# A change to a kernel

A Trainium2 kernel in raw Bass. Each change is traced through the code before it is run; then its result is given, and at the end why.

## The inputs

From the reference program:

~~~python
kernel_name = 'mk_adaln_d1_jaxref_r8_e18a4b'
~~~

The reference program's inputs, by name, type and shape:

~~~text
L0_attn_x: float32 [2, 1024, 256]
L0_attn_Wq: float32 [256, 256]
L0_attn_Wk: float32 [256, 256]
L0_attn_Wv: float32 [256, 256]
L0_attn_Wg1: float32 [256, 16]
L0_attn_Wg2: float32 [16, 256]
L0_attn_bg2: float32 [256]
L0_attn_Wgate: float32 [256, 256]
L0_attn_norm_w: float32 [16]
L0_attn_Wo: float32 [256, 256]
L0_ffn_gate_w: float32 [8, 256]
L0_ffn_expert_fc1: float32 [8, 176, 256]
L0_ffn_expert_fc2: float32 [8, 176, 256]
L0_ffn_expert_proj: float32 [8, 256, 176]
L0_ffn_shared_fc1: float32 [704, 256]
L0_ffn_shared_fc2: float32 [704, 256]
L0_ffn_shared_proj: float32 [256, 704]
L0_ffn_shared_gate_w: float32 [1, 256]
L0_c: float32 [2, 256]
L0_wmod: float32 [256, 1536]
~~~

## The kernel

This version passes the check below. Parts that the changes do not touch are left out, as marked.

~~~python
from contextlib import ExitStack
import concourse.bass as bass
# ... lines 3 to 8 stand in the diff
AX_X = mybir.AxisListType.X
P = 128
BATCH, SEQ, HID = 2, 1024, 256
HEADS, HEAD = 16, 16
CHUNK = 64
# ... lines 14 to 16 left out
NE, TOPK, FE, FS = 8, 2, 176, 704
TOK = BATCH * SEQ
KC = HID // P
NTILE = TOK // P
BLK = 512
NBLK = TOK // BLK
BPB = SEQ // BLK
TPB = BLK // P
CPB = BLK // CHUNK
NPAIR = P // 32
# ... lines 27 to 29 left out
EGRP = 8
# ... lines 31 to 35 left out
XPAIRS = EGRP // 2
ESTRIDE = TOK + P
SPARE = ESLOTS - TOPK * TOK // P
XS_ROWS = NE * ESTRIDE + SPARE * P
NTH = NTILE // 2
HX = HID + 7
NOWHERE = 1 << 20
TRAIN = 8
X_TOK, X_W0, X_BATCH, X_TURN, X_DW, X_NONE, X_EXP = range(HID, HX)
# ... lines 45 to 54 left out
def unit_order():
    units = [(("MODC", 0, 0), 2), (("XT", 0, 0), BANKS["XT", 0]), (("XT", 0, 1), BANKS["XT", 1])]
    ring = [2]
    def put(kind, blk, j):
        own = FIRST_BANKS if blk == 0 and kind in "VKQ" else {}
        units.append(((kind, blk, j), own.get((kind, j), BANKS[kind, j])))
# ... lines 61 to 63 left out
    def part(kind, blk, i):
        turn(*([("SD", blk, 0), ("SD", blk, 1)] if kind == "D" else [("SA", blk, i)] + [("SB", blk, i)][:i < FTS - 1]))
    def fill(s, place):
        for kind, blk, i in FILL.get((s, place), ()):
            part(kind, blk, i)
# ... lines 69 to 73 left out
    for s in range(NBLK):
# ... lines 75 to 91 left out
        for kind, j in (("KT", 0), ("KT", 1)):
            put(kind, s, j)
# ... lines 94 to 119 left out
    for f in range(EARLY_UP, FTS):
        units += [((kind, NBLK - 1, f), TAIL_BANKS[f][n]) for n, kind in enumerate(("SA", "SB")[:1 + (f < FTS - 1)])]
    units += [(("SD", NBLK - 1, n), n) for n in range(2)]
    return units
SHARED_PARTS = [(kind, blk, i) for blk in range(NBLK - 1)
                for kind, n in (("U", FTS), ("D", 1)) for i in range(n)]
# ... lines 126 to 137 left out
def free_dims(ap, dims):
    return bass.AP(ap.tensor, ap.offset, [list(ap.ap[0])] + [list(d) for d in dims])
def adaln_moe(nc, x, cT, wmod, wq, wk, wv, wg1, wg2, bg2, wgate, norm_w, wo,
              router, e_up, e_down, s_up, s_down, out):
    with ExitStack() as ctx:
        def sb(name, shape, dt=F32):
            return ctx.enter_context(nc.sbuf_tensor(name, shape, dt))
        def ps(name, shape):
# ... lines 146 to 152 stand in the diff
        at_ps = [ps(f"at_ps{j}", [P, 512]) for j in range(NPAIR)]
        o_ps = [ps("o_even", [P, 512]), ps("o_odd", [P, 512])]
# ... lines 155 to 161 stand in the diff
        lr_bias = sb("lr_bias", [P, 1])
        za = sb("za", [P, KC, BLK])
        h2T_of = [h2T[:, 0, :, :], h2T[:, 1, :, :], za[:, :, :], hT[:, :, :]]
        ktok = xn2[:, :, :].rearrange("p t (g c) -> p t g c", g=KC)
        gate_pair = sb("gate_pair", [P, 2, KC, BLK])
# ... lines 167 to 182 left out
        vpad_odd = part(2 * KC * NPAIR * 64).rearrange("p (t r w) -> p t r w", t=2, r=KC * NPAIR)
        wmod_sb = hs[:, :, :].rearrange("p f n -> p (f n)").rearrange("p (k n) -> p k n", k=KC)
        yin = arena[:, 0:NBLK * TOPK * TPB * HID].rearrange("p (q k t c) -> p q k t c", q=NBLK, k=TOPK, t=TPB)
        taken[0] = 0
        eup = part(NE * KC * 2 * FE).rearrange("p (e k n) -> p e k n", e=NE, k=KC)
# ... lines 188 to 193 stand in the diff
        gbase = sb("gbase", [P, KC, CPB])
        f_base = sb("f_base", [P, KC, CPB])
        f_last = sb("f_last", [P, KC, CPB])
        f_all = sb("f_all", [P, KC, CPB])
# ... lines 198 to 204 stand in the diff
        yT = sb("yT", [P, KC, BLK])
        sg = sb("sg", [P, 2, KC, BLK])
        tmp = sb("tmp", [P, 2, HID])
        rows = sb("rows", [P, BATCH, 4, HID])
        GA, SB_, CB1, GB = range(4)
# ... lines 210 to 235 left out
        ident = sb("ident", [P, P])
# ... lines 237 to 250 left out
        logits = sb("logits", [P, NTILE, NROUT])
        top8 = sb("top8", [P, NTILE, 8])
        top8i = sb("top8i", [P, NTILE, 8], U32)
        topf = sb("topf", [P, TOPK, NTILE])
        sgate_e = sb("sgate_e", [P, NTILE])
        sgate = sb("sgate", [P, NTILE])
        dtop = sb("dtop", [P, NTILE, TOPK])
        psum_p = sb("psum_p", [P, NTILE])
        prec = sb("prec", [P, NTILE])
        pw = sb("pw", [P, NTILE, TOPK])
# ... lines 261 to 269 left out
        row_u = sb("row_u", [P, ESLOTS], U32)
        end_u = sb("end_u", [P, NE], U32)
        pos = sb("pos", [P, TOPK, NTILE])
        pos_u = sb("pos_u", [P, TOPK, NTILE], U32)
        texp = sb("texp", [P, ESLOTS])
        texp_u = sb("texp_u", [P, ESLOTS], U32)
        texp1 = sb("texp1", [P, ESLOTS])
        tok_i = sb("tok_i", [P, NTILE], I32)
        second = sb("second", [P, XPAIRS, 2])
        turned = sb("turned", [P, XPAIRS, 2, 3])
        goal = sb("goal", [P, XPAIRS, 2, 3])
        goal_u = sb("goal_u", [P, ESLOTS], U32)
        row_step, row_gain = sq[:, 0, 0:HID], sq[:, 1, :].rearrange("p (a n) -> p a n", a=2)
        yout = er_pos[:, :, :].rearrange("p a (t c) -> p a t c", t=2)
        ld_x = [sem(f"ld_x{i}") for i in range(NBLK)]
        ld_c, ld_mod, ld_wg, ld_wgate, ld_wv, ld_wk, ld_wq, ld_wo, ld_rout, ld_sh, ld_ex = (
            sem(n) for n in ("ld_c", "ld_mod", "ld_wg", "ld_wgate", "ld_wv", "ld_wk", "ld_wq",
                             "ld_wo", "ld_rout", "ld_sh", "ld_ex"))
        xs_zero = sem("xs_zero")
        ones_ready = sem("ones_ready")
        const_pool, ident_ready, zero_ready, kv_full = sem("const_pool"), sem("ident_ready"), sem("zero_ready"), sem("kv_full")
        modf_ready, mod_stored, ld_rows = sem("modf_ready"), sem("mod_stored"), sem("ld_rows")
        unit_full, modr_full, nmr_ready, ld_modr = sem("unit_full"), sem("modr_full"), sem("nmr_ready"), sem("ld_modr")
        dve_step, act_step, pool_step = sem("dve_step"), sem("act_step"), sem("pool_step")
        csil_ready, csilb_ready, modc_ready, modr_ready, rows_ready = (
            sem(n) for n in ("csil_ready", "csilb_ready", "modc_ready", "modr_ready", "rows_ready"))
        ln_var, ln_rstd = [sem("ln1_var"), sem("ln2_var")], [sem("ln1_rstd"), sem("ln2_rstd")]
        xn_ready, ht_ready, tt_ready = sem("xn_ready"), sem("ht_ready"), sem("tt_ready")
        zabs_done, zmin_done, zln_done = sem("zabs_done"), sem("zmin_done"), sem("zln_done")
        r_ready, gbase_ready = sem("r_ready"), sem("gbase_ready")
        neg_ready, pos_ready, fac_ready = sem("neg_ready"), sem("pos_ready"), sem("fac_ready")
        sg_ready, v_ready, kh_ready, qeo_ready, qf_ready = (
            sem(n) for n in ("sg_ready", "v_ready", "kh_ready", "qeo_ready", "qf_ready"))
        ktok_ready, kvin_ready, state_ready, decay_ready, tst_ready = (
            sem(n) for n in ("ktok_ready", "kvin_ready", "state_ready", "decay_ready", "tst_ready"))
        at_full, atm_ready, set_used = (sem(n) for n in ("at_full", "atm_ready", "set_used"))
        ms_full = sem("ms_full")
        sq_ready, mln_done, rms_ready, m_ready, y_ready = (
            sem(n) for n in ("sq_ready", "mln_done", "rms_ready", "m_ready", "y_ready"))
        woev_done, x1_ready, h2tok_ready, h2T_ready = (
            sem(n) for n in ("woev_done", "x1_ready", "h2tok_ready", "h2T_ready"))
        logit_ready, sge_ready, sgate_ready = sem("logit_ready"), sem("sge_ready"), sem("sgate_ready")
        silu_done, hs_ready, shev_done = sem("silu_done"), sem("hs_ready"), sem("shev_done")
# ... lines 313 to 320 stand in the diff
        weights_ready, row_ready, end_ready = sem("weights_ready"), sem("row_ready"), sem("end_ready")
        gain_ready, sdn_scaled = sem("gain_ready"), sem("sdn_scaled")
        rt_ready = sem("rt_ready")
        goal_ready, texp1_ready, odd_ready = sem("goal_ready"), sem("texp1_ready"), sem("odd_ready")
        ld_y = [sem(f"ld_y{i}") for i in range(NBLK)]
        comb_done, out_stored = sem("comb_done"), [sem(f"out_stored{i}") for i in range(TPB)]
        def v_rows(s, t):
            return vpad_odd[:, t] if t < 2 and s % 2 else vpad[:, t]
        def released(key):
            kind, blk, j = key
# ... lines 331 to 348 left out
            }[kind]
        def bank(key):
            return (work + at_ps[2:] + at_ps[:2])[BANK_OF[key]]
# ... lines 352 to 364 left out
        def _(sp):
# ... lines 366 to 369 left out
            sp.wait_ge(zero_ready, 4)
# ... lines 371 to 413 left out
            sp.wait_ge(zero_ready, 7)
            for i in range(0, SPARE, TPB):
                r0 = NE * ESTRIDE + i * P
                sp.dma_start(xs_dram[r0:r0 + TPB * P, :].rearrange("(t p) c -> p t c", p=P),
                             zero_row.unsqueeze(1).broadcast_to([P, TPB, HX])).then_inc(xs_zero, 16)
            sp.wait_ge(end_ready, 1)
            rreg = [sp.alloc_register(f"row{u}") for u in range(EGRP)]
            sp.load(rreg, end_u[0:1, 0:NE])
            for r in rreg:
                end = sp.snap(r, min_val=0, max_val=XS_ROWS - P)
                sp.dma_start(xs_dram[bass.ds(end, P), :], zero_row).then_inc(xs_zero, 16)
            sp.wait_ge(row_ready, 1)
            sp.wait_ge(xs_zero, 16 * (SPARE // TPB + NE))
# ... lines 427 to 433 stand in the diff
            with sp.Fori(0, ESLOTS // EGRP - 1) as grp:
# ... lines 435 to 441 stand in the diff
                sp.wait_ge(s, 16 * len(range(j, ETILES, 4)))
            for q in range(NBLK):
                for k in range(TOPK):
                    r0 = k * TOK + q * BLK
                    sp.dma_start(yin[:, q, k, :, :], ys_dram[r0:r0 + BLK, :].rearrange("(t p) c -> p t c", p=P)
                                 ).then_inc(ld_y[q], 16)
            for t in range(NTILE):
                sp.wait_ge(comb_done, t + 1)
                sp.dma_start(out[t * P:(t + 1) * P, :], x_sb[:, t, :]).then_inc(out_stored[t % TPB], 16)
            for s in out_stored:
                sp.wait_ge(s, 16 * (NTILE // TPB))
        @block.gpsimd
        def _(pool):
# ... lines 455 to 457 left out
            g.memset(wg1_sb[:, :, :], 0.0).then_inc(zero_ready, 1)
            g.memset(wg2_sb[:, :], 0.0).then_inc(zero_ready, 1)
            g.memset(rout_sb[:, :, :], 0.0).then_inc(zero_ready, 1)
            steps.did(g.memset(lr_bias[:, :], 0.0))
            g.memset(eps_c[:, :], EPS).then_inc(zero_ready, 1)
            steps.did(g.memset(ident[:, :], 0.0))
            steps.sync()
            g.affine_select(out=ident[:, :], in_=ident[:, :], compare_op=ALU.not_equal, fill=1.0,
# ... lines 466 to 493 left out
            steps.did(g.iota(tok_i[:, :], [[P, NTILE]], base=-NOWHERE, channel_multiplier=1))
            steps.sync()
            steps.did(g.tensor_copy(h2tok[:, :, X_TOK], tok_i[:, :]))
            steps.did(g.memset(h2tok[:, :, X_TURN], float(TOK)))
            steps.did(g.memset(h2tok[:, :, X_NONE], 0.0))
            for b in range(BATCH):
                steps.did(g.memset(h2tok[:, b * (NTILE // BATCH):(b + 1) * (NTILE // BATCH), X_BATCH], float(b)))
# ... lines 501 to 507 left out
            steps.did(g.memset(vpad_odd, 0.0))
            steps.sync()
            g.memset(vpad, 0.0).then_inc(zero_ready, 1)
            g.memset(atm, 0.0).then_inc(zero_ready, 1)
            steps.did(g.memset(decay[:, :, :, :], 0.0))
# ... lines 513 to 523 stand in the diff
                    b = s - 1
                    for e in range(2):
                        pool.wait_ge(rms_ready, 2 * b + e + 1)
                        if e == 0:
                            pool.wait_ge(sg_ready, 2 * b + 2)
                        m = sq[:, e, :].rearrange("p (g t l) -> p g t l", g=KC, t=TPB)
                        g.tensor_tensor(m, m, tokens_of_chunks(sg[:, b % 2, :, :], e), ALU.mult).then_inc(m_ready, 1)
                if s < NBLK:
# ... lines 532 to 546 left out
                    ins = g.tensor_tensor(
                        tst[:, :, 1:CPB, :], state[:, s % 2, :, :, 0:CPB - 1].rearrange("p g v c -> p g c v"),
                        tmask[:, :, 1:CPB, :], ALU.mult)
                    if not first:
                        steps.did(ins)
                        steps.sync()
                        ins = g.tensor_tensor(tst[:, :, 0, :], state[:, 1 - s % 2, :, :, CPB - 1],
# ... lines 554 to 571 stand in the diff
                pool.wait_ge(ld_xt[slot], 32 * (q // XPAIRS + 1))
                if q >= XPAIRS:
                    pool.wait_ge(y_out, 2 * (q - XPAIRS) + 2)
                for u in range(2):
                    steps.did(g.tensor_scalar(second[:, slot, u:u + 1], xt[:, slot, u, X_EXP:X_EXP + 1],
                                              texp1[:, 2 * q + u:2 * q + u + 1], None, ALU.is_equal))
                steps.sync()
                steps.did(g.tensor_tensor(turned[:, slot, :, :], xt[:, slot, :, X_TURN:X_NONE + 1],
                                          second[:, slot, :].unsqueeze(2).broadcast_to([P, 2, 3]), ALU.mult))
                steps.sync()
                g.tensor_tensor(goal[:, slot, :, :], turned[:, slot, :, :], xt[:, slot, :, X_TOK:X_BATCH + 1],
                                ALU.add).then_inc(goal_ready, 2)
                pool.wait_ge(goal_ready, 2 * q + 2)
                steps.did(g.tensor_scalar(goal_u[:, 2 * q:2 * q + 2], goal[:, slot, :, 0], float(NOWHERE), None, ALU.add))
                steps.sync()
            def put_rows(q):
                for u in range(min(2, ETILES - 2 * q)):
                    i = 2 * q + u
                    pool.wait_ge(y_out, i + 1)
                    g.indirect_dma_start(out=ys_dram, out_offset=bass.IndirectOffsetOnAxis(ap=goal_u[:, i:i + 1], axis=0),
                                         in_=yout[:, q % 2, u, :], in_offset=None, bounds_check=TOPK * TOK - 1,
# ... lines 593 to 614 left out
        def _(act):
# ... lines 616 to 624 left out
            act.wait_ge(zero_ready, 4)
# ... lines 626 to 631 left out
            def evac_mod_rows():
                act.wait_ge(modr_full, 1)
                a.activation(mod_raw, o_ps[0][:, 0:HID], ACT.Copy).then_inc(modr_ready, 1)
            def fill(s, place, part=slice(None)):
                for kind, blk, f in FILL.get((s, place), ())[part]:
                    if kind == "U":
                        silu_up(act, a, blk, f)
            def evac_h2T(b, ks=range(KC)):
                for k in ks:
                    wait_unit(act, ("HT", b, k))
                    a.activation(h2T_of[b][:, k, :], bank(("HT", b, k))[:, :], ACT.Copy).then_inc(h2T_ready, 1)
            def evac_router(b):
# ... lines 644 to 646 left out
                a.activation(rt_sb[:, :], bank(("RT", b, 0))[:, 0:P], ACT.Copy).then_inc(rt_ready, 1)
# ... lines 648 to 651 left out
            def evac_v(s, jj):
                wait_unit(act, ("V", s, jj))
                for t in range(2):
                    ins = a.activation(free_dims(v_rows(s, 2 * jj + t)[:, 0, 0:1], [[64, KC * NPAIR], [48, 2], [1, HEAD]]),
                                       bank(("V", s, jj))[:, t * HID:(t + 1) * HID]
                                       .rearrange("p (r h v) -> p r h v", h=2, v=HEAD), ACT.Copy)
                ins.then_inc(v_ready, 1)
            def evac_xT(s):
                row = s // BPB
                for k in range(KC):
                    wait_unit(act, ("XT", s, k))
                    a.activation(hT[:, k, :], bank(("XT", s, k))[:, :], ACT.Identity,
                                 bias=cols[:, 0, k, row:row + 1], scale=cols[:, 1, k, row:row + 1]).then_inc(ht_ready, 1)
# ... lines 665 to 705 left out
            def out_rms(b):
                for e in range(2):
                    act.wait_ge(ms_full, 2 * b + e + 1)
                    a.activation(sq[:, e, :], at_ps[e][:, :], ACT.Ln, bias=eps_c[:, 0:1]).then_inc(mln_done, 1)
# ... lines 710 to 712 left out
            def weight_exps(hf):
                tl = slice(hf * NTH, (hf + 1) * NTH)
                act.wait_ge(dlog_ready, 2 * hf + 2)
                steps.did(a.activation(dlog[hf], dlog[hf], ACT.Exp))
                steps.did(a.activation(pw[:, tl, :], dtop[:, tl, :], ACT.Exp))
                steps.sync()
                a.activation(dtop[:, tl, :], dtop[:, tl, :], ACT.Copy).then_inc(pexp_ready, 1)
# ... lines 720 to 723 left out
            for s in range(NBLK + 1):
# ... lines 725 to 740 left out
                if s < NBLK:
                    if h >= 0:
                        rstd_of(1, h + 1, h)
                    if b < 0:
                        act.wait_ge(zero_ready, 5)
# ... lines 746 to 774 left out
                    weight_exps(0)
                if FILL.get((s, "norm")):
                    silu_tables()
                    fill(s, "norm")
                if s < NBLK:
# ... lines 780 to 785 stand in the diff
                                     ACT.Copy).then_inc(ktok_ready, 1)
                if s + 1 < NBLK:
                    evac_xT(s + 1)
                    evac_low_rank(s + 1)
                    z_abs(s + 1)
# ... lines 791 to 797 left out
            evac_router(NBLK - 1)
            exp_ln_tables()
            sgate_exp(NBLK - 1)
            weight_exps(1)
            silu_tables()
# ... lines 803 to 810 stand in the diff
            evac_rows(0, 0)
            evac_rows(1, 1)
            fill(NBLK, "scatter", slice(-EARLY_UP, None))
            act.wait_ge(texp_ready, 1)
            act.wait_ge(ld_ex, 16 * (NE + 3))
            ereg = [act.alloc_register(f"odd_expert{u}") for u in range(EGRP)]
# ... lines 817 to 819 left out
            def copy_odd_rows(w, e):
                a.activation(tail_odd[CHUNK:CHUNK + FE1, w % 2, :], edn[0:FE1, 0, bass.ds(e, 1), :].rearrange("p a n -> p (a n)"),
                             ACT.Copy).then_inc(odd_ready, 1)
            def group(i0, q0, tiles=EGRP, first=False, last=False):
                act.load(ereg, texp_u[0:1, bass.ds(i0, EGRP)])
                e = [act.snap(r, min_val=0, max_val=NE - 1) for r in ereg]
                for u in range(tiles):
                    expert_silu(i0 + u, u)
                    if u % 2:
                        if first and u < 4:
                            copy_odd_rows(u // 2, e[u])
# ... lines 831 to 837 stand in the diff
            group(ESLOTS - EGRP, ESLOTS // 2 - XPAIRS, tiles=ETILES - ESLOTS + EGRP, last=True)
            for f in range(EARLY_UP, FTS):
                silu_up(act, a, NBLK - 1, f)
        def pick_experts(dve, v, steps, hf):
            tl = slice(hf * NTH, (hf + 1) * NTH)
            steps.did(v.tensor_copy(topf[:, :, tl], top8i[:, tl, 0:TOPK].rearrange("p t k -> p k t")))
            steps.sync()
            for k in range(TOPK):
                steps.did(v.tensor_tensor(onehot[hf][:, k, :, :], iota_f[:, 0:NE].unsqueeze(1).broadcast_to([P, NTH, NE]),
                                          topf[:, k, tl].unsqueeze(2).broadcast_to([P, NTH, NE]), ALU.is_equal))
            steps.sync()
            v.tensor_tensor(picked[hf], onehot[hf][:, 0, :, :], onehot[hf][:, 1, :, :], ALU.add).then_inc(picked_ready, 1)
            v.tensor_tensor(dlog[hf], logits[:, tl, 0:NE], top8[:, tl, 0:1].broadcast_to([P, NTH, NE]),
# ... lines 851 to 853 left out
            steps.did(v.tensor_scalar(h2tok[:, tl, X_EXP], topf[:, 1, tl], 1.0, None, ALU.add))
        def token_weights(dve, v, steps, hf):
            tl = slice(hf * NTH, (hf + 1) * NTH)
            dve.wait_ge(pexp_ready, hf + 1)
            steps.did(v.tensor_reduce(psum_p[:, tl], dlog[hf], AX_X, ALU.add))
# ... lines 859 to 863 left out
            steps.did(v.tensor_copy(h2tok[:, tl, X_W0], pw[:, tl, 0]))
            steps.sync()
            v.tensor_tensor(h2tok[:, tl, X_DW], pw[:, tl, 1], pw[:, tl, 0], ALU.subtract).then_inc(weights_ready, 1)
        def copy_ranks(dve, v, hf, bank_):
            te = bank_[:, NTH * NE:2 * NTH * NE].rearrange("p (t e) -> p e t", t=NTH)
            v.tensor_copy(tot[hf], te).then_inc(rank_read, 1)
            v.tensor_copy(posf[hf], bank_[:, 0:NTH * NE].rearrange("p (t e) -> p t e", t=NTH)).then_inc(rank_read, 1)
        def positions(dve, v, steps, hf):
            dve.wait_ge(rank_read, 2 * hf + 2)
            tl = slice(hf * NTH, (hf + 1) * NTH)
            steps.did(v.tensor_tensor_scan(incl[hf].rearrange("p e t -> p (e t)"),
                                           rowreset[:, :, :].rearrange("p e t -> p (e t)"),
                                           tot[hf].rearrange("p e t -> p (e t)"), 0.0, ALU.mult, ALU.add))
            steps.sync()
            steps.did(v.tensor_tensor(base[hf], incl[hf], tot[hf], ALU.subtract))
            steps.sync()
            steps.did(v.tensor_tensor(base[hf], base[hf], ebase[:, :].unsqueeze(2).broadcast_to([P, NE, NTH]), ALU.add))
            steps.sync()
            steps.did(v.tensor_tensor(posf[hf], posf[hf], base[hf].rearrange("p e t -> p t e"), ALU.add))
            steps.did(v.tensor_tensor(ebase[:, :], ebase[:, :], incl[hf][:, :, NTH - 1], ALU.add))
            steps.sync()
            for k in range(TOPK):
                steps.did(v.tensor_tensor(pprod[hf], onehot[hf][:, k, :, :], posf[hf], ALU.mult))
                steps.sync()
                steps.did(v.tensor_reduce(pos[:, k, tl], pprod[hf], AX_X, ALU.add))
                steps.sync()
            v.tensor_copy(pos_u[:, :, tl], pos[:, :, tl]).then_inc(posu_ready, 1)
        def tile_tables(dve, v, steps):
            v.tensor_copy(end_u[:, :], ebase[:, :]).then_inc(end_ready, 1)
            steps.did(v.scalar_tensor_tensor(out=gap[:, :], in0=iota_f[:, 0:NE], scalar=-float(ESTRIDE), in1=ebase[:, :],
                                             op0=ALU.mult, op1=ALU.add))
            steps.sync()
            steps.did(v.tensor_scalar(cnt_i[:, :], gap[:, :], float(P - 1), None, ALU.add))
# ... lines 897 to 901 left out
            steps.did(v.tensor_tensor_scan(tend[:, :], ones[:, 0:NE], ntl[:, :], 0.0, ALU.mult, ALU.add))
            steps.did(v.tensor_scalar(gap[:, :], ntl[:, :], -float(P), float(ESTRIDE), ALU.mult, ALU.add))
# ... lines 904 to 908 left out
            steps.did(v.tensor_reduce(texp[:, :], tge[:, :, :], AX_X, ALU.add))
            steps.sync()
            steps.did(v.tensor_reduce(row_at[:, :], tgap[:, :, :], AX_X, ALU.add))
            v.tensor_scalar(texp_u[:, :], texp[:, :], float(NE - 1), None, ALU.min).then_inc(texp_ready, 1)
            v.tensor_scalar(texp1[:, :], texp[:, :], 1.0, None, ALU.add).then_inc(texp1_ready, 1)
            steps.sync()
            steps.did(v.scalar_tensor_tensor(out=row_at[:, :], in0=iota_f[:, :], scalar=float(P), in1=row_at[:, :],
                                             op0=ALU.mult, op1=ALU.add))
# ... lines 917 to 919 left out
        def _(dve):
# ... lines 921 to 930 left out
            def ln_rows(which, n, dst, tile0, last_sem):
# ... lines 932 to 935 left out
                for t in range(TPB):
                    ins = v.tensor_scalar(dst[:, t, :], x_sb[:, tile0 + t, :], rstd[:, which, t:t + 1],
                                          nmr[:, which, t:t + 1], ALU.mult, ALU.add)
# ... lines 939 to 951 left out
            v.tensor_scalar(cols[:, 1, :, :], modc[:, 1, :, :], 1.0, None, ALU.add).then_inc(modc_ready, 1)
            def finish_mod_rows():
# ... lines 954 to 961 left out
                steps.did(v.scalar_tensor_tensor(out=mod_gain, in0=sgn, scalar=-1.0, in1=mag, op0=ALU.add, op1=ALU.mult))
                steps.sync()
                one = mod_raw[32 * CB1:32 * CB1 + 32, :]
                v.tensor_scalar(one, one, 1.0, None, ALU.add).then_inc(modf_ready, 1)
# ... lines 966 to 988 left out
            def add_scaled_down(jj):
                wait_unit(dve, ("SD", NBLK - 1, jj))
                for t in range(2):
                    tile = (NBLK - 1) * TPB + 2 * jj + t
                    ins = v.scalar_tensor_tensor(
                        out=x_sb[:, tile, :], in0=bank(("SD", NBLK - 1, jj))[:, t * HID:(t + 1) * HID],
                        scalar=sgate[:, tile:tile + 1], in1=x_sb[:, tile, :], op0=ALU.mult, op1=ALU.add)
                    ins.then_inc(comb_done, 1)
            def add_down(blk, jj):
# ... lines 998 to 1011 left out
                steps.did(v.tensor_tensor(xv, xv, tmp[:, :, :], ALU.add))
                if (blk, jj) == (NBLK - 2, 1):
                    scale_sdn()
            def fill(s, place, part=slice(None)):
                for kind, blk, i in FILL.get((s, place), ())[part]:
                    if kind == "U":
# ... lines 1018 to 1033 left out
            def sgate_of(b):
                tl = slice(b * TPB, (b + 1) * TPB)
                dve.wait_ge(sge_ready, b + 1)
                steps.did(v.tensor_scalar(sgate[:, tl], sgate_e[:, tl], 1.0, None, ALU.add))
# ... lines 1038 to 1048 left out
            def log_gate(s, gr):
# ... lines 1050 to 1058 left out
                v.tensor_tensor_scan(gk[:, gr, :], resets[:, :], gk[:, gr, :], 0.0,
                                     ALU.mult, ALU.add).then_inc(r_ready, 1)
            def mask_scores(n):
                if n >= 2:
                    dve.wait_ge(set_used, n - 1)
                for j in MASK_ORDER:
                    dve.wait_ge(at_full, NPAIR * n + j + 1)
# ... lines 1066 to 1078 stand in the diff
                for e in range(2):
                    dve.wait_ge(m_ready, 2 * b + e + 1)
                    ov = o_ps[e][:, :].rearrange("p (g t l) -> p g t l", g=KC, t=TPB)
                    yv = yT[:, :, :].rearrange("p g (t h l) -> p g t h l", t=TPB, h=2)[:, :, :, e, :]
                    v.tensor_tensor(yv, ov, sq[:, e, :].rearrange("p (g t l) -> p g t l", g=KC, t=TPB),
                                    ALU.mult).then_inc(y_ready, 1)
            def add_out(b, jj):
# ... lines 1086 to 1092 left out
                steps.did(v.tensor_tensor(xv, xv, tmp[:, :, :], ALU.add))
                steps.sync()
            def next_state(s):
# ... lines 1096 to 1099 left out
                for e in range(2):
                    dve.wait_ge(kv_full, 2 * s + e + 1)
                    fl = f_last[:, :, :].rearrange("p g (t h) -> p g t h", h=2)[:, :, :, e]
                    v.tensor_tensor(kv_v[:, :, :, e, :], at_ps[e][:, 0:256].rearrange("p (g t v) -> p g t v", g=KC, t=TPB),
# ... lines 1104 to 1106 left out
                if s % BPB:
                    steps.did(v.tensor_tensor(carry[:, :, :], state[:, 1 - s % 2, :, :, CPB - 1],
                                              f_all[:, :, 0:1].broadcast_to([P, KC, 32]), ALU.mult))
                    steps.sync()
                    steps.did(v.tensor_tensor(kv_in[:, :, :, 0], kv_in[:, :, :, 0], carry[:, :, :], ALU.add))
# ... lines 1112 to 1114 left out
                v.tensor_tensor_scan(state[:, s % 2, :, :, :].rearrange("p g v c -> p (g v c)"),
                                     decay[:, :, :, :].rearrange("p g v c -> p (g v c)"),
                                     kv_in[:, :, :, :].rearrange("p g v c -> p (g v c)"), 0.0,
                                     ALU.mult, ALU.add).then_inc(state_ready, 1)
            dve.wait_ge(const_pool, 1)
            z_min(0)
            for s in range(NBLK + 1):
# ... lines 1122 to 1126 left out
                if b >= 0:
                    if s == 1:
                        dve.wait_ge(zero_ready, 6)
# ... lines 1130 to 1206 left out
            copy_ranks(dve, v, 1, at_ps[1])
# ... lines 1208 to 1211 left out
            def expert_h(i, u):
                dve.wait_ge(esilu_done, i + 1)
                v.tensor_tensor(hidden(u), at_ps[2 + u % 2][:, FE:2 * FE], hidden(u), ALU.mult).then_inc(h_ready, 1)
# ... lines 1215 to 1217 left out
            def row_gains(i, u):
                if not isinstance(i, int) or i:
                    dve.wait_ge(y_out, i)
                dve.wait_ge(goal_ready, i + 2)
                for t in range(2):
                    v.scalar_tensor_tensor(out=row_gain[:, t, :], in0=row_step, scalar=goal[:, (u // 2) % XPAIRS, t, 2:3],
                                           in1=rows[:, 0, GB, :], op0=ALU.mult, op1=ALU.add).then_inc(gain_ready, 1)
            def evac_y(i0, q0, u):
                dve.wait_ge(down_full, q0 + u // 2 + 1)
                dve.wait_ge(gain_ready, i0 + u + 2 - u % 2)
                v.scalar_tensor_tensor(out=yout[:, (u // 2) % 2, u % 2, :], in0=work[u % 2][:, 0:HID],
                                       scalar=goal[:, (u // 2) % XPAIRS, u % 2, 1:2], in1=row_gain[:, u % 2, :],
                                       op0=ALU.mult, op1=ALU.mult).then_inc(y_out, 1)
            def y_slot_free(i0, u):
                n = 16 * (u // 4)
                if not isinstance(i0, int) or i0 or n:
                    dve.wait_ge(ys_stored[u % 4], i0 * 4 + n)
            def group(i0, q0, tiles=EGRP, first=False):
                for u in range(0, tiles, 2):
                    expert_h(i0 + u, u)
                    if u or not first:
                        evac_hT(q0 + u // 2 - 1, (u // 2 - 1) % XPAIRS)
                        row_gains(i0 + u - 2 if u else i0 - 2, (u - 2) % EGRP)
                    if u + 1 < tiles:
                        expert_h(i0 + u + 1, u + 1)
                    for t in range(2):
                        if u:
                            y_slot_free(i0, u - 2 + t)
                            evac_y(i0, q0, u - 2 + t)
                        elif not first:
                            y_slot_free(i0 - EGRP, EGRP - 2 + t)
                            evac_y(i0 - EGRP, q0 - XPAIRS, EGRP - 2 + t)
# ... lines 1250 to 1253 left out
            with dve.Fori(1, ESLOTS // EGRP - 1) as grp:
                group(grp * EGRP, grp * XPAIRS)
            group(ESLOTS - EGRP, ESLOTS // 2 - XPAIRS, tiles=ETILES - ESLOTS + EGRP)
            evac_hT(EPAIRS - 1, XPAIRS - 1)
            row_gains(ETILES - 1, EGRP - 2)
            y_slot_free(ESLOTS - EGRP, EGRP - 2)
            evac_y(ESLOTS - EGRP, ESLOTS // 2 - XPAIRS, EGRP - 2)
            def combine(n):
# ... lines 1262 to 1265 left out
                steps.did(v.tensor_tensor(y0, y0, y1, ALU.add))
                steps.sync()
                xv = x_sb[:, t:t + 2, :]
                if t >= NTILE - TPB:
                    steps.did(v.tensor_tensor(xv, y0, xv, ALU.add))
                else:
                    v.tensor_tensor(xv, y0, xv, ALU.add).then_inc(comb_done, 2)
# ... lines 1273 to 1276 left out
            combine(NTILE // 2 - 1)
# ... lines 1278 to 1280 left out
        def shared_up(pe, t_, begin, blk, f, kinds=("SA", "SB")):
# ... lines 1282 to 1291 left out
            for kind in kinds:
                w = ("SA", "SB").index(kind)
                o = begin((kind, blk, f))
# ... lines 1295 to 1298 left out
        def shared_down(pe, t_, begin, blk, between=lambda: None):
# ... lines 1300 to 1326 left out
        def _(pe):
# ... lines 1328 to 1339 left out
            def idle_products(n):
                for _ in range(n):
                    t_.matmul(at_ps[0][:, 0:P], ones[:, :], ones[:, :], start=True, stop=True)
# ... lines 1343 to 1362 left out
            def score(n, q, j):
                tl, gr = q // KC, q % KC
                r = slice(32 * j, 32 * j + 32)
                for e in range(2):
                    c = 4 * (n % 2) + 2 * tl + e
                    ins = t_.matmul(at_ps[j][CHUNK * e:CHUNK * (e + 1), q * P:(q + 1) * P],
# ... lines 1369 to 1419 left out
            def fill(s, place, part=slice(None)):
                for kind, blk, i in FILL.get((s, place), ())[part]:
                    if kind == "U":
                        shared_up(pe, t_, begin, blk, i)
                    else:
                        shared_down(pe, t_, begin, blk)
            def transpose_h2(b, ks=range(KC)):
                pe.wait_ge(h2tok_ready, b + 1)
# ... lines 1428 to 1434 stand in the diff
                o = begin(("RT", b, 0))
                for k in range(KC):
                    for t in range(TPB):
                        ins = t_.matmul(o[32 * t:32 * t + 32, 0:P], rout_sb[:, k, :], h2T_of[b][:, k, t * P:(t + 1) * P],
                                        start=(k == 0), stop=(k == KC - 1), skip_group_check=True)
                ins.then_inc(unit_full, 1)
            def logits_by_token(b):
                pe.wait_ge(rt_ready, b + 1)
                o = begin(("RX", b, 0))
                t_.transpose(o[:, 0:P], rt_sb[:, :], ident[:, :]).then_inc(unit_full, 1)
            def ranks(hf, o, done):
                pe.wait_ge(picked_ready, hf + 1)
                pv = picked[hf].rearrange("p t e -> p (t e)")
# ... lines 1448 to 1458 left out
            def transpose_x(s):
                pe.wait_ge(xn_ready, s + 1)
                for k in range(KC):
                    o = begin(("XT", s, k))
                    for t in range(TPB):
                        ins = t_.transpose(o[:, t * P:(t + 1) * P], xn[:, t, k * P:(k + 1) * P], ident[:, :])
# ... lines 1465 to 1480 left out
            def mean_squares(b):
                for e in range(2):
                    pe.wait_ge(sq_ready, 2 * b + e + 1)
                    t_.matmul(at_ps[e][:, :], bd16[:, :], sq[:, e, :], start=True, stop=True).then_inc(ms_full, 1)
            def key_rows(s):
                for gr in range(KC):
                    o = begin(("KT", s, gr))
                    pe.wait_ge(kh_ready, 2 * s + gr + 1)
                    for t in range(TPB):
                        ins = t_.transpose(o[:, t * P:(t + 1) * P], kh[:, gr, t * P:(t + 1) * P], ident[:, :])
# ... lines 1491 to 1502 left out
            def key_values(s, e):
# ... lines 1504 to 1509 left out
                for gr in range(KC):
                    for t in range(TPB):
                        reg = slice((gr * TPB + t) * 32, (gr * TPB + t + 1) * 32)
                        for j in range(NPAIR):
                            r = slice(32 * j, 32 * j + 32)
                            ins = t_.matmul(at_ps[e][r, reg], ktok[ks, t, gr, r],
# ... lines 1516 to 1615 left out
            fill(NBLK, "ln")
            transpose_h2(NBLK - 1)
            fill(NBLK, "transposed")
            router(NBLK - 1)
            logits_by_token(NBLK - 1)
# ... lines 1621 to 1636 stand in the diff
            def up(i, u, e):
                pe.wait_ge(xT_ready, i + 1)
                at_least(pe, h_ready, i, -1)
                for k in range(KC):
                    ins = t_.matmul(at_ps[2 + u % 2][:, 0:2 * FE], xT[:, u % 2, k * P:(k + 1) * P],
                                    eup[:, bass.ds(e, 1), k, :].rearrange("p a n -> p (a n)"), start=(k == 0), stop=(k == KC - 1))
                ins.then_inc(up_full, 1)
            def hid_T(i, q, w, tiles=2):
                pe.wait_ge(h_ready, i + tiles)
                at_least(pe, hTe_ready, q, -1)
                o, hid = o_ps[w % 2], esil[:, w % 2, :]
                for t in range(tiles):
                    f0 = t * (ODD0 + FE1)
                    t_.transpose(o[:, t * P:(t + 1) * P], hid[:, f0:f0 + P], ident[:, :])
                m = FE1 if tiles == 1 else CHUNK + FE1
                t_.transpose(o[0:m, 2 * P:3 * P], hid[:, P:P + m], ident[:, :]).then_inc(hTp_full, 1)
            def down(i, q, w, e, tiles=2):
                pe.wait_ge(hTe_ready, q + 1)
                if isinstance(i, int) and i == 0:
                    pe.wait_ge(hs_ready, FTS * (NBLK - 1) + EARLY_UP)
                at_least(pe, y_out, i, 0)
                for t in range(tiles):
                    main = edn_odd if t else edn[:, 0, :, :]
                    t_.matmul(work[t][:, 0:HID], hTe[:, w % 2, t * P:(t + 1) * P],
                              main[:, bass.ds(e[t], 1), :].rearrange("p a n -> p (a n)"), start=True, stop=False)
                ins = t_.matmul(work[0][:, 0:HID], hTe[0:FE1, w % 2, 2 * P:3 * P],
                                edn[0:FE1, 1, bass.ds(e[0], 1), :].rearrange("p a n -> p (a n)"), start=False, stop=True)
                if tiles == 2:
# ... lines 1665 to 1669 left out
            ereg = [pe.alloc_register(f"expert{u}") for u in range(EGRP)]
            def fetch_experts(i0):
                pe.load(ereg, texp_u[0:1, bass.ds(i0, EGRP)])
            eprev = [pe.alloc_register(f"expert_prev{u}") for u in range(2)]
            def group(i0, q0, before=None, tiles=EGRP, last=False):
                e = [pe.snap(r, min_val=0, max_val=NE - 1) for r in ereg]
                def pair_behind(step, u):
                    if u:
                        step(i0 + u - 2, q0 + u // 2 - 1, u // 2 - 1, e[u - 2:u])
                    elif before is not None:
# ... lines 1680 to 1692 stand in the diff
                    if u == 0:
                        for r, v_ in zip(eprev, e[-2:]):
                            pe.reg_mov(r, v_)
                        if not last:
                            fetch_experts(i0 + EGRP)
            def previous():
                return [pe.snap(r, min_val=0, max_val=NE - 1) for r in eprev]
            pe.wait_ge(texp_ready, 1)
            fetch_experts(0)
# ... lines 1702 to 1709 stand in the diff
            group(0, 0)
            with pe.Fori(1, ESLOTS // EGRP - 1) as grp:
                group(grp * EGRP, grp * XPAIRS, before=previous())
            group(ESLOTS - EGRP, ESLOTS // 2 - XPAIRS, before=previous(), tiles=ETILES - ESLOTS + EGRP, last=True)
            hid_T(ETILES - 1, EPAIRS - 1, XPAIRS - 1, tiles=1)
            shared_up(pe, t_, begin, NBLK - 1, EARLY_UP, kinds=("SB",))
            down(ETILES - 1, EPAIRS - 1, XPAIRS - 1, previous()[0:1], tiles=1)
# ... lines 1717 to 1721 left out
def kernel(**inputs):
# ... lines 1723 to 1741 left out
    for name, a in arrays.items():
        a = np.ascontiguousarray(a)
        data[f"in_{name}"] = a
        args[name] = nc.dram_tensor(f"in_{name}", a.shape, mybir.dt.from_np(a.dtype), kind="ExternalInput").ap()
    out = nc.dram_tensor("out_rows", (TOK, HID), F32, kind="ExternalOutput").ap()
# ... lines 1747 to 1749 left out
~~~

## The check

Each version is built for the chip and then run in the instruction-level simulator with its race detector on. The run must end, and the outputs must be finite and agree with the reference within bounds. A version can fail by a data race, a semaphore race, a deadlock, NaN or inf, wrong values, a read of memory that it has not written, or a refusal by the build. The simulator fills memory that was never written with NaN and refuses most reads of bytes that still belong to an earlier tile.

## Change 1, to the kernel above

~~~diff
--- before.py
+++ after.py
@@ -3,6 +3,7 @@
 from concourse import mybir
 F32 = mybir.dt.float32
 U32 = mybir.dt.uint32
+U16 = mybir.dt.uint16
 I32 = mybir.dt.int32
 ALU = mybir.AluOpType
 ACT = mybir.ActivationFunctionType
@@ -146,7 +147,7 @@
             return ctx.enter_context(nc.psum_tensor(name, shape, F32))
         def sem(name):
             return ctx.enter_context(nc.semaphore(name))
-        xs_dram = nc.dram_tensor("xs_sorted", (XS_ROWS, HX), F32, kind="Internal").ap()
+        xs_dram = nc.dram_tensor("xs_sorted", (XS_ROWS, HX), U32, kind="Internal").ap()
         mod_dram = nc.dram_tensor("mod_rows", (BATCH, 4 * HID), F32, kind="Internal").ap()
         ys_dram = nc.dram_tensor("ys_tokens", (TOPK * TOK, HID), F32, kind="Internal").ap()
         work = [ps("work0", [P, 512]), ps("work1", [P, 512])]
@@ -155,7 +156,8 @@
         x_sb = sb("x_sb", [P, NTILE, HID])
         xn = sb("xn", [P, TPB, HID])
         xn2 = sb("xn2", [P, TPB, HID])
-        h2tok = sb("h2tok", [P, NTILE, HX])
+        h2row = sb("h2tok", [P, NTILE, HX], U32)
+        h2tok = h2row[:, :, :].bitcast(F32)
         h2T = sb("h2T", [P, 2, KC, BLK])
         hT = sb("hT", [P, KC, BLK])
         tT = sb("tT", [P, BLK])
@@ -188,6 +190,9 @@
         edn = part(2 * NE * HID).rearrange("p (k e n) -> p k e n", e=NE, k=2)
         tail_odd = xn2[:, 0:2, :]
         xt = h2tok[:, 0:EGRP, :].rearrange("p (a t) c -> p a t c", t=2)
+        xt_words = h2row[:, 0:EGRP, :].rearrange("p (a t) c -> p a t c", t=2)
+        xp = h2row[:, EGRP:2 * EGRP, :].rearrange("p t c -> p (t c)")[:, 0:EGRP * HID].rearrange(
+            "p (t c) -> p t c", t=EGRP).bitcast(U16).rearrange("p t (w n) -> p t w n", w=2 * KC)
         xT = part(2 * KC * P).rearrange("p (a n) -> p a n", a=2)
         hTe = part(2 * 3 * P).rearrange("p (a n) -> p a n", a=2)
         esil = part(2 * EPW).rearrange("p (a n) -> p a n", a=2)
@@ -198,7 +203,7 @@
         decay = sb("decay", [P, KC, 32, CPB])
         kv_in = sb("kv_in", [P, KC, 32, CPB])
         state = sb("state", [P, 2, KC, 32, CPB])
-        zero_row = state[:, :, :, :, :].rearrange("p a g v c -> p (a g v c)")[:, 0:HX]
+        zero_row = state[:, :, :, :, :].rearrange("p a g v c -> p (a g v c)")[:, 0:HX].bitcast(U32)
         carry = sb("carry", [P, KC, 32])
         tmask = sb("tmask", [P, KC, CPB, 32])
         sq = sb("sq", [P, 2, 512])
@@ -313,8 +318,9 @@
         picked_ready, rank_full, rank_read, dlog_ready, pexp_ready, posu_ready, texp_ready = (
             sem(n) for n in ("picked_ready", "rank_full", "rank_read", "dlog_ready", "pexp_ready", "posu_ready",
                              "texp_ready"))
-        xs_ready, ld_xt, xt_full, xT_ready, up_full, esilu_done, h_ready = (
-            sem("xs_ready"), [sem(f"ld_xt{i}") for i in range(XPAIRS)], sem("xt_full"), sem("xT_ready"),
+        ld_xp, planes_ready = [sem(f"ld_xp{i}") for i in range(XPAIRS)], sem("planes_ready")
+        xs_ready, ld_xt, xT_ready, up_full, esilu_done, h_ready = (
+            sem("xs_ready"), [sem(f"ld_xt{i}") for i in range(XPAIRS)], sem("xT_ready"),
             sem("up_full"), sem("esilu_done"), sem("h_ready"))
         hTp_full, hTe_ready, down_full, y_out, ys_stored = (
             sem("hTp_full"), sem("hTe_ready"), sem("down_full"), sem("y_out"), [sem(f"ys_st{i}") for i in range(4)])
@@ -427,7 +433,8 @@
             sp.wait_ge(xs_ready, 16 * TOPK * NTILE)
             def load_tile(u):
                 row = sp.snap(rreg[u], min_val=0, max_val=XS_ROWS - P)
-                sp.dma_start(xt[:, u // 2, u % 2, :], xs_dram[bass.ds(row, P), :]).then_inc(ld_xt[u // 2], 16)
+                sp.dma_start_transpose(xp[:, u, :, :], xs_dram[bass.ds(row, P), 0:HID].bitcast(U16)).then_inc(ld_xp[u // 2], 16)
+                sp.dma_start(xt_words[:, u // 2, u % 2, HID:HX], xs_dram[bass.ds(row, P), HID:HX]).then_inc(ld_xt[u // 2], 16)
             sp.load(rreg, row_u[0:1, 0:EGRP])
             for u in range(EGRP):
                 load_tile(u)
@@ -435,7 +442,7 @@
                 sp.load(rreg, row_u[0:1, bass.ds(grp * EGRP + EGRP, EGRP)])
                 for u in range(EGRP):
                     if u % 2 == 0:
-                        sp.wait_ge(xt_full, grp * EGRP + u + 2)
+                        sp.wait_ge(xT_ready, grp * EGRP + u + 2)
                         sp.wait_ge(goal_ready, grp * EGRP + u + 2)
                     load_tile(u)
             for j, s in enumerate(ys_stored):
@@ -513,11 +520,18 @@
             steps.sync()
             def tokens_of_chunks(ap, e):
                 return ap.rearrange("p g (t h l) -> p g t h l", t=TPB, h=2)[:, :, :, e, :]
+            def split_rows(b):
+                pool.wait_ge(h2tok_ready, b + 1)
+                words = xn2[:, :, :].bitcast(U16).rearrange("p t (c a) -> p t a c", a=2)
+                g.tensor_copy(h2row[:, b * TPB:(b + 1) * TPB, 0:HID].bitcast(U16).rearrange("p t (a c) -> p t a c", a=2),
+                              words).then_inc(planes_ready, 1)
             for s in range(NBLK + 1):
                 def whole_queries(gr):
                     pool.wait_ge(qeo_ready, 4 * s + 2 * gr + 2)
                     g.tensor_tensor(qf[:, gr, :].rearrange("p (c l) -> p c l", c=CPB), qeo[:, gr, :, 0, :],
                                     qeo[:, gr, :, 1, :], ALU.add).then_inc(qf_ready, 1)
+                if s >= 2:
+                    split_rows(s - 2)
                 if s < NBLK:
                     whole_queries(0)
                 if s >= 1:
@@ -554,18 +568,20 @@
                                               tmask[:, :, 0, :], ALU.mult)
                     ins.then_inc(tst_ready, 1)
                     pool.wait_ge(tst_ready, s + 1)
-            g.memset(zero_row, 0.0).then_inc(zero_ready, 1)
+            g.memset(zero_row.bitcast(F32), 0.0).then_inc(zero_ready, 1)
             for hf in range(2):
                 pool.wait_ge(posu_ready, hf + 1)
                 pool.wait_ge(weights_ready, hf + 1)
-                pool.wait_ge(h2tok_ready, NBLK // 2 * (hf + 1))
+                if hf == 1:
+                    split_rows(NBLK - 1)
+                pool.wait_ge(planes_ready, NBLK // 2 * (hf + 1))
                 for n in range(TOPK * NTH):
                     k, t = n // NTH, hf * NTH + n % NTH
                     sent = hf * TOPK * NTH + n
                     if sent and sent % TRAIN == 0:
                         pool.wait_ge(xs_ready, 16 * sent)
                     g.indirect_dma_start(out=xs_dram, out_offset=bass.IndirectOffsetOnAxis(ap=pos_u[:, k, t:t + 1], axis=0),
-                                         in_=h2tok[:, t, :], in_offset=None).then_inc(xs_ready, 16)
+                                         in_=h2row[:, t, :], in_offset=None).then_inc(xs_ready, 16)
             pool.wait_ge(texp1_ready, 1)
             def goals(q):
                 slot = q % XPAIRS
@@ -780,6 +796,8 @@
                     if s == 0:
                         evac_mod_rows()
                     evac_v(s, 1)
+                    if h >= 0:
+                        act.wait_ge(planes_ready, h + 1)
                     for gr in range(KC):
                         wait_unit(act, ("KT", s, gr))
                         a.activation(ktok[:, :, gr, :], bank(("KT", s, gr))[:, :].rearrange("p (t c) -> p t c", t=TPB),
@@ -803,8 +821,10 @@
             fill(NBLK, "top2")
             fill(NBLK, "scatter", slice(0, -EARLY_UP))
             def evac_rows(i, u):
-                act.wait_ge(xt_full, i + 1)
-                a.activation(xT[:, u % 2, :], at_ps[u % 2][:, 0:KC * P], ACT.Copy).then_inc(xT_ready, 1)
+                if u % 2 == 0:
+                    act.wait_ge(ld_xp[u // 2], 32 * (i // EGRP + 1) if isinstance(i, int) else (i - u) * (32 // EGRP) + 32)
+                a.activation(xT[:, u % 2, :].bitcast(U16).rearrange("p (k n a) -> p a k n", k=KC, a=2),
+                             xp[:, u, :, :].rearrange("p (a k) n -> p a k n", a=2), ACT.Copy).then_inc(xT_ready, 1)
             def expert_silu(i, u):
                 act.wait_ge(up_full, i + 1)
                 a.activation(hidden(u), at_ps[2 + u % 2][:, 0:FE], ACT.Silu).then_inc(esilu_done, 1)
@@ -831,7 +851,7 @@
                         else:
                             odd_rows(q0 + u // 2, u // 2, e[u])
                     if not (last and u + 2 >= tiles):
-                        evac_rows(i0 + u + 2, u)
+                        evac_rows(i0 + u + 2, (u + 2) % EGRP)
             group(0, 0, first=True)
             with act.Fori(1, ESLOTS // EGRP - 1) as grp:
                 group(grp * EGRP, grp * XPAIRS)
@@ -1066,13 +1086,14 @@
                     v.copy_predicated(atm[:, n % 2, j, :], causal[:, :, :].bitcast(U32).rearrange("p r l -> p (r l)"),
                                       at_ps[j][:, :]).then_inc(atm_ready, 1)
             def h2_rows(b):
+                if b >= 1:
+                    dve.wait_ge(planes_ready, b)
                 ln_rows(1, b + 1, xn2, b * TPB, None)
                 steps.sync()
-                ht = h2tok[:, b * TPB:(b + 1) * TPB, 0:HID]
                 bc = [rows[:, b // BPB, w, :].unsqueeze(1).broadcast_to([P, TPB, HID]) for w in (CB1, SB_)]
                 steps.did(v.tensor_tensor(xn2[:, :, :], xn2[:, :, :], bc[0], ALU.mult))
                 steps.sync()
-                v.tensor_tensor(ht, xn2[:, :, :], bc[1], ALU.add).then_inc(h2tok_ready, 1)
+                v.tensor_tensor(xn2[:, :, :], xn2[:, :, :], bc[1], ALU.add).then_inc(h2tok_ready, 1)
             def gated_out(b):
                 if b == 0:
                     dve.wait_ge(ld_rows, 16 * BATCH)
@@ -1428,7 +1449,7 @@
                 for k in ks:
                     o = begin(("HT", b, k))
                     for t in range(TPB):
-                        ins = t_.transpose(o[:, t * P:(t + 1) * P], h2tok[:, b * TPB + t, k * P:(k + 1) * P], ident[:, :])
+                        ins = t_.transpose(o[:, t * P:(t + 1) * P], xn2[:, t, k * P:(k + 1) * P], ident[:, :])
                     ins.then_inc(unit_full, 1)
             def router(b):
                 pe.wait_ge(h2T_ready, 2 * b + 2)
@@ -1621,16 +1642,6 @@
             assert FILL[NBLK, "top2"] == [("D", 1, 0)]
             shared_down(pe, t_, begin, 1, between=lambda: ranks(1, at_ps[1], rank_full))
             fill(NBLK, "scatter", slice(0, -EARLY_UP - 1))
-            def rows_T(i, u):
-                if u % 2 == 0:
-                    pe.wait_ge(ld_xt[u // 2], 32 * (i // EGRP + 1) if isinstance(i, int) else i0_loads(i, u))
-                at_least(pe, xT_ready, i, -1)
-                for k in range(KC):
-                    ins = t_.transpose(at_ps[u % 2][:, k * P:(k + 1) * P], xt[:, u // 2, u % 2, k * P:(k + 1) * P],
-                                       ident[:, :])
-                ins.then_inc(xt_full, 1)
-            def i0_loads(i, u):
-                return (i - u) * (32 // EGRP) + 32
             def at_least(eng, s, i, d):
                 if not isinstance(i, int) or i + d > 0:
                     eng.wait_ge(s, i + d if d else i)
@@ -1680,13 +1691,9 @@
                         step(i0 - 2, q0 - 1, XPAIRS - 1, before)
                 for u in range(0, tiles, 2):
                     up(i0 + u, u, e[u])
-                    if not (last and u + 2 >= tiles):
-                        rows_T(i0 + u + 2, (u + 2) % EGRP)
                     pair_behind(lambda i, q, w, _: hid_T(i, q, w), u)
                     if u + 1 < tiles:
                         up(i0 + u + 1, u + 1, e[u + 1])
-                        if not (last and u + 3 >= tiles):
-                            rows_T(i0 + u + 3, (u + 3) % EGRP)
                     if last and u + 2 >= tiles:
                         shared_up(pe, t_, begin, NBLK - 1, EARLY_UP, kinds=("SA",))
                     pair_behind(down, u)
@@ -1702,8 +1709,6 @@
             fill(NBLK, "scatter", slice(-EARLY_UP - 1, -EARLY_UP))
             pe.wait_ge(mln_done, 2 * NBLK)
             pe.wait_ge(rank_read, 4)
-            rows_T(0, 0)
-            rows_T(1, 1)
             fill(NBLK, "scatter", slice(-EARLY_UP, None))
             pe.wait_ge(ld_ex, 16 * (NE + 3))
             pe.wait_ge(shev_done, 2 * NBLK - 2)
~~~

### Trace

**Step 1, hunks in order.**
- A `U16` name is added.
- `xs_dram` becomes U32.
- `h2row` is the U32 tensor and `h2tok` its F32 view.
- `xt_words` covers rows 0..7; `xp` covers rows 8..15 as U16 `[P, 8, 4, 128]`.
- `zero_row` is viewed as U32.
- `xt_full` goes; `ld_xp[4]` and `planes_ready` arrive.
- `load_tile` becomes a transposing DMA into `xp` plus a 7-word DMA into `xt_words`. Its reuse wait becomes `xT_ready`.
- Pool gains `split_rows`, and the scatter waits on `planes_ready`.
- ACT waits on `planes_ready` before `ktok`. `evac_rows` reads `xp`, with a changed slot argument.
- `h2_rows` leaves its result in `xn2`, and `transpose_h2` reads `xn2`.
- `rows_T` and its calls are removed from PE.

**Step 2, layout of the planes.** Does the half-word shuffle return the same fp32 words? `split_rows` reads `xn2` as `(c a)` and writes `(a c)`. A row therefore holds 256 low halves, then 256 high halves. The DMA source is 128 rows by 512 half-words, and the destination is `[P, 4, 128]`. Under the block order w, element [p, w, n] is half-word 128w+p of row n. Thus w = 2a+k, which `"p (a k) n -> p a k n"` names. The output `"p (k n a) -> p a k n"` puts half a into word 128k+n. Word 128k+n on partition p is channel 128k+p of row n, the layout that the removed `t_.transpose` gave. Pool and ACT copy uint16 values; even through fp32 these are exact, being below 2^24. The numbers close, given that block order.

**Step 3, legality of the new DMA.** Is the transpose legal? The Trainium skill (DMA Transpose) asks for HWDGE, an SBUF destination, 2-byte elements, a partition count that is a multiple of 16, and 32-byte alignment. SP issues it, 128 rows are read, and the dtype is U16. `xp` starts 8·263·4 = 8416 bytes into the tensor, which is 263·32. Each tile adds 1024 bytes. The tensor's own base address is not printed. No other printed queue issues a transpose, so the two-stream corruption does not arise. `xp` needs 2048 words of the 8·263 = 2104 in those rows, so it stays within bounds. The runtime row has the same `snap` bounds as before: at most XS_ROWS − 128.

**Step 4, other operand types.** `zero_row` is U32 when it is stored into U32 `xs_dram`, and the scatter is U32 to U32, so neither is a cast. Pool's memset uses the F32 view. The ACT operands have three free dims at most, in SBUF. Pool's `split_rows` operands are `[P, 4, 2, 256]`, also in SBUF. Later uses of `h2tok` slice an AP of the same shape.

**Step 5, can loads overwrite rows still being scattered?** `xp` and `xt_words` overlay the rows that the indirect DMAs read. Before any load SP executes `sp.wait_ge(xs_ready, 16 * TOPK * NTILE)`, which is 512, the total of all 32 scatters. Everything that wrote those rows precedes the scatters through `planes_ready` and `weights_ready`.

**Step 6, semaphore values of the tile loop.** At the start, 8 tiles raise each `ld_xp` to 32.
- `evac_rows(0, 0)` waits for 32 on `ld_xp[0]`. Tile 1 shares that wait.
- In group 0, u=6 calls `evac_rows(8, 0)`, which waits for 32·2 = 64.
- In the loop at grp=2, u=6 gives i−u = 24 and 24·4+32 = 128, the fourth round.
- At u=0 in the same group, tile 18 goes to slot 2: i−u = 16, giving 96, the third round.
- The last group has base 32 and seven tiles. `evac_rows(38, 6)` waits for 160 on `ld_xp[3]`, five rounds of 32.

Can a later round's increments meet an earlier wait? SP reloads slot pair u only after `xT_ready >= grp*8+u+2`, so ACT has already passed the earlier wait and read both tiles. `goal_ready` does the same for `ld_xt` and `xt_words`. Both increments of a pair are needed at each wait, so no partial count passes.

**Step 7, write after read on `xT`.** The wait on `xt_full` used to precede the ACT write. Now ACT runs `expert_silu(i0+u)`, waiting `up_full >= i+1`, and then writes the same slot for i+2. `up` posts `up_full` on its last matmul, and matmuls complete in order, so tile i's reads of `xT[:, u % 2]` have ended. For tiles 0 and 1 the bytes belong to the reset arena. `ld_xp` follows all scatters, of which those of hf=1 follow `posu_ready` 2 and therefore `ranks(1)` on PE and the attention before it.

**Step 8, removed PE work.** The PE waits on `ld_xt` and on `xT_ready` i−1 went with `rows_T`. `up` still waits `xT_ready >= i+1`. `at_ps[0]` and `at_ps[1]` lose their writer and their reader together. `at_ps[2 + u % 2]` remains guarded by `h_ready`. `at_least` is still defined before use.

**Step 9, `xn2` as a three-way buffer.** `xn2` is also `ktok`, and later `tail_odd`. DVE writes it in `h2_rows(b)`; Pool and PE now read it; ACT then writes `ktok`. Pool's read is closed by `act.wait_ge(planes_ready, h + 1)` and `dve.wait_ge(planes_ready, b)`. PE's read needs the HT transposes of block h to precede the KT units that ACT waits for, or ACT's own `evac_h2T` to come first. `unit_full` follows PE order, and the calls of `transpose_h2` and `key_rows` in the loop are left out. Nothing printed puts HT after KT. The last reuse, `h2_rows(3)` over PE's HT(2) reads, also rests on left-out waits in `ln_rows` and the DVE program. `tail_odd` is written after `evac_rows(0, 0)`, hence after every split; PE's transposes of block 3 precede `ranks(1)`.

**Step 10, new cycle?** Pool at trip s waits `h2tok_ready >= s-1` before `whole_queries` and before `m_ready` for s−1. If DVE called `h2_rows(s-2)` after `gated_out(s-1)`, both would stop. The call site is left out. ACT's `rstd_of(1, h + 1, h)` stands early in the trip, which suits an early `h2_rows`. After the loop, `split_rows(3)` waits for `posu_ready` 2. DVE and PE reach that from `xn2` without Pool's split of block 3, so no cycle forms. `h2_rows(3)` needs `planes_ready` 3, met by Pool's trip s=4. The hf=0 scatter needs only 2.

**Step 11, weighing.** The layout, counts and tile-loop reuse hold. The open places are PE's read of `xn2` against the next writer, a possible race, then the place of `split_rows` in Pool's trip, a possible hang, and the builder's acceptance of this transposing DMA. The riskiest new access is `transpose_h2` reading `xn2` before ACT writes `ktok`. The line expected to close it is `wait_unit(act, ("KT", s, gr))`, if HT precedes KT on PE. The forecast is a pass.

Verdict before the run: it passes the check (chance of passing: 73 in 100).

### Result

The version passed the check. It also gave the right result on a Trainium2 chip.

## Why change 1 passed

A near version produced NaN or inf:

~~~text
NonfiniteError: h2tok has 60 nan elements, 0.1782319391634981%
~~~

From that version to this one (the hunks that bear on the fault; 2 others are left out):

~~~diff
--- before.py
+++ after.py
@@ -148,5 +148,5 @@
         def sem(name):
             return ctx.enter_context(nc.semaphore(name))
-        xs_dram = nc.dram_tensor("xs_sorted", (XS_ROWS, HX), F32, kind="Internal").ap()
+        xs_dram = nc.dram_tensor("xs_sorted", (XS_ROWS, HX), U32, kind="Internal").ap()
         mod_dram = nc.dram_tensor("mod_rows", (BATCH, 4 * HID), F32, kind="Internal").ap()
         ys_dram = nc.dram_tensor("ys_tokens", (TOPK * TOK, HID), F32, kind="Internal").ap()
@@ -157,5 +157,6 @@
         xn = sb("xn", [P, TPB, HID])
         xn2 = sb("xn2", [P, TPB, HID])
-        h2tok = sb("h2tok", [P, NTILE, HX])
+        h2row = sb("h2tok", [P, NTILE, HX], U32)
+        h2tok = h2row[:, :, :].bitcast(F32)
         h2T = sb("h2T", [P, 2, KC, BLK])
         hT = sb("hT", [P, KC, BLK])
@@ -202,5 +204,5 @@
         kv_in = sb("kv_in", [P, KC, 32, CPB])
         state = sb("state", [P, 2, KC, 32, CPB])
-        zero_row = state[:, :, :, :, :].rearrange("p a g v c -> p (a g v c)")[:, 0:HX]
+        zero_row = state[:, :, :, :, :].rearrange("p a g v c -> p (a g v c)")[:, 0:HX].bitcast(U32)
         carry = sb("carry", [P, KC, 32])
         tmask = sb("tmask", [P, KC, CPB, 32])
@@ -522,5 +524,5 @@
                 pool.wait_ge(h2tok_ready, b + 1)
                 words = xn2[:, :, :].bitcast(U16).rearrange("p t (c a) -> p t a c", a=2)
-                g.tensor_copy(h2tok[:, b * TPB:(b + 1) * TPB, 0:HID].bitcast(U16).rearrange("p t (a c) -> p t a c", a=2),
+                g.tensor_copy(h2row[:, b * TPB:(b + 1) * TPB, 0:HID].bitcast(U16).rearrange("p t (a c) -> p t a c", a=2),
                               words).then_inc(planes_ready, 1)
             for s in range(NBLK + 1):
@@ -567,5 +569,5 @@
                     ins.then_inc(tst_ready, 1)
                     pool.wait_ge(tst_ready, s + 1)
-            g.memset(zero_row, 0.0).then_inc(zero_ready, 1)
+            g.memset(zero_row.bitcast(F32), 0.0).then_inc(zero_ready, 1)
             for hf in range(2):
                 pool.wait_ge(posu_ready, hf + 1)
@@ -580,5 +582,5 @@
                         pool.wait_ge(xs_ready, 16 * sent)
                     g.indirect_dma_start(out=xs_dram, out_offset=bass.IndirectOffsetOnAxis(ap=pos_u[:, k, t:t + 1], axis=0),
-                                         in_=h2tok[:, t, :], in_offset=None).then_inc(xs_ready, 16)
+                                         in_=h2row[:, t, :], in_offset=None).then_inc(xs_ready, 16)
             pool.wait_ge(texp1_ready, 1)
             def goals(q):
~~~

The change stores half-word planes where fp32 rows stood. `split_rows` writes 256 low halves and then 256 high halves, so a 32-bit word of the row joins two halves of neighbouring channels. Such a word is only bits. Two low halves are mantissa tails, and read as fp32 the pair can have an all-ones exponent and be a NaN.

The near version kept these words in an F32 tensor and scattered them with `in_=h2tok[:, t, :]`. Its message gives 60 elements as 0.1782319…%, hence 60 / 0.001782319 = 33664 = 128 · 263 elements. That is exactly one tile `[P, HX]`, likely the source operand of that scatter. The rule, from the message, is that what a DMA reads as F32 must be finite.

In this version `h2row = sb("h2tok", [P, NTILE, HX], U32)` and `in_=h2row[:, t, :]` move the same bytes as integers, so no fp32 reading of the planes takes place. `xs_dram` is U32 as well, so the scatter stays a same-dtype copy. `zero_row` follows it, being viewed as U32 for SP's stores, while Pool's memset uses `zero_row.bitcast(F32)`. The F32 view `h2tok` is left for the seven extra columns, which hold real numbers.

The near version on a chip is not run.

The trace in hindsight. The forecast was right, but the risk shown by the near version was not examined. Step 4 took U32 only as a matter of casts ("so neither is a cast") and did not ask what an F32 view of the packed halves holds.

Recounted: 8 · 263 · 4 = 8416 = 263 · 32; waits 64, 96, 128 and 160; 16 · 2 · 16 = 512.

Steps 9 and 10 rested on left-out call sites of `transpose_h2`, `key_rows` and `h2_rows`. Step 3 left the base address open, and step 2 assumed the block order of the transpose. The pass settles these for the simulator: no race on `xn2`, no hang, the DMA accepted and the layout right. The right result on the chip supports the layout there; it does not prove the absence of a race.

To carry over. When a change packs pieces of fp32 words into other words, check the dtype under which each later instruction, DMA copies included, reads those bytes: this checker refuses NaN patterns in what a DMA reads as F32, even though only bits are moved.
